# A change to a kernel

A Trainium2 kernel in raw Bass. Each change is traced through the code before it is run; then its result is given, and at the end why.

## The inputs

The reference program's inputs, by name, type and shape:

~~~text
x: float32 [64, 32, 256]
ctx_1024: float32 [64, 257, 256]
L0_xattn_Wq: float32 [256, 256]
L0_xattn_bq: float32 [256]
L0_xattn_Wk: float32 [256, 256]
L0_xattn_bk: float32 [256]
L0_xattn_Wv: float32 [256, 256]
L0_xattn_bv: float32 [256]
L0_xattn_Wo: float32 [256, 256]
L0_xattn_bo: float32 [256]
L0_attn_W_attn: float32 [768, 256]
L0_attn_b_attn: float32 [768]
L0_attn_W_proj: float32 [256, 256]
L0_attn_b_proj: float32 [256]
L0_ffn_router_w: float32 [8, 256]
L0_ffn_router_b: float32 [8]
L0_ffn_expert_w: float32 [8, 256, 256]
L0_ffn_expert_b: float32 [8, 256]
~~~

## The kernel

This version passes the check below. Parts that the changes do not touch are left out, as marked.

~~~python
from contextlib import ExitStack
import concourse.bass as bass
from concourse import mybir
F32 = mybir.dt.float32
BF16 = mybir.dt.bfloat16
I32 = mybir.dt.int32
ALU = mybir.AluOpType
ACT = mybir.ActivationFunctionType
AX = mybir.AxisListType
P = 128
B, LQ, D = 64, 32, 256
LK = 257
# ... lines 13 to 16 left out
G = 4
NG = B // G
T = 4
ROWS = G * T
W = LK + 1
SCALE = 0.25
EPS = 1e-5
SHIFT = 8.0
ROUND = 1.5 * 2.0 ** 23
TOL = 2e-5
GUESS = (-0.0292, -0.0017, -0.1859, 0.264)
ACT_ROWS = (range(4), range(4, 7), range(7, 10))
DVE_ROWS = range(10, 16)
JUNK = 4
SLOW_STEPS = 40
class Tile:
# ... lines 33 to 35 left out
    def plus(self, d):
        return Tile(self.i, self.c + d, self.per)
    def from_two(self):
        return not (isinstance(self.n, int) and self.c < 2)
def normalise(nc, block, x_sb, ident, x_nt, sbuf, psum, sem):
    stats = sbuf("ln_stats", [P, NG, 6])
    mv = sbuf("ln_mv", [P, NG, 2])
    var, inv, root = sbuf("ln_var", [P, NG]), sbuf("ln_inv", [P, NG]), sbuf("ln_root", [P, NG])
# ... lines 44 to 48 left out
    def vector(dve):
        v = nc.vector
        for g in range(NG):
            ins = v.bn_stats(stats[:, g, :], x_sb[:, g, :])
# ... lines 53 to 60 left out
        v.reciprocal(inv[:, :], var[:, :]).then_inc(inv_made, 1)
        dve.wait_ge(root_made, 1)
        dve.wait_ge(inv_made, 1)
        v.tensor_tensor(inv[:, :], root[:, :], root[:, :], ALU.mult).then_inc(dve_ln, 1)
        dve.wait_ge(dve_ln, 4)
        v.tensor_tensor(inv[:, :], inv[:, :], var[:, :], ALU.mult).then_inc(dve_ln, 1)
        dve.wait_ge(dve_ln, 5)
        v.tensor_scalar(inv[:, :], inv[:, :], -0.5, 1.5, ALU.mult, ALU.add).then_inc(dve_ln, 1)
        dve.wait_ge(dve_ln, 6)
        v.tensor_tensor(root[:, :], root[:, :], inv[:, :], ALU.mult).then_inc(dve_ln, 1)
        dve.wait_ge(dve_ln, 7)
        for g in range(NG):
            if g >= 2:
                dve.wait_ge(turned, g - 1)
            v.tensor_scalar(x_n[:, g % 2, :], x_sb[:, g, :], mv[:, g, 0:1], root[:, g:g + 1], ALU.subtract, ALU.mult
                            ).then_inc(normed, 1)
    def scalar(act):
        act.wait_ge(inv_made, 1)
        nc.scalar.activation(root[:, :], inv[:, :], ACT.Sqrt).then_inc(root_made, 1)
# ... lines 80 to 83 left out
    def tensor(pe):
        for g in range(NG):
# ... lines 86 to 88 left out
            for c in range(NC):
                mm = nc.tensor.transpose(turned_ps[:, g % 2, c * P:(c + 1) * P], x_n[:, g % 2, c * P:(c + 1) * P], ident[:, :])
            mm.then_inc(turned, 1)
    return vector, scalar, tensor, kept
def queries(nc, a, x_sb, ident, quad_mask, wk, wv, wo, bk, q_t, vl_dram, row):
    with ExitStack() as ctx:
        sb = lambda name, shape, dt=F32: ctx.enter_context(nc.sbuf_tensor(name, shape, dt))
        sem = lambda name: ctx.enter_context(nc.semaphore(name))
# ... lines 97 to 102 left out
        last = sb("last", [P, NC, B])
# ... lines 104 to 112 left out
        with nc.Block() as block:
            ln_vector, ln_scalar, ln_tensor, ln_kept = normalise(nc, block, x_sb, ident, x_nt, sb, ps, sem)
            @block.sync
            def _(sp):
                sp.dma_start(x_sb[:, :, :], a["x"]).then_inc(x_in, 16)
                sp.dma_start(ident[:, :], a["ident"]).then_inc(c_in, 16)
                sp.dma_start(quad_mask[:, :], a["quad_mask"]).then_inc(c_in, 16)
                for t, name in ((wq, "wq"), (wk, "wk"), (wv, "wv"), (wo, "wo"), (bq, "bq"), (bk, "bk"), (bv, "bv"),
                                (bo, "bo"), (last, "ctx_last")):
                    sp.dma_start(t[:], a[name]).then_inc(w_in, 16)
                sp.wait_ge(widened, 1)
                sp.dma_start(vl_dram, vl_wide[:, :, :]).then_inc(vl_out, 16)
# ... lines 125 to 131 left out
            def _(dve):
# ... lines 133 to 136 left out
                for c in range(NC):
                    ins = nc.vector.tensor_copy(bv_b[:, c, :], bv[:, c:c + 1].to_broadcast([P, P]))
# ... lines 139 to 147 left out
                nc.vector.tensor_tensor(x_sb[:, :, :], x_sb[:, :, :], row[:, :].unsqueeze(1).to_broadcast([P, NG, D]),
# ... lines 149 to 151 left out
            def _(act):
                ln_scalar(act)
                act.wait_ge(prepared, 4)
                for k in range(8):
                    act.wait_ge(q_made, k + 1)
                    m, n = k % 2, k // 2
                    nc.scalar.activation(q_t[:, m, n * 512:(n + 1) * 512], q_ps[:, k % 2, :], ACT.Identity,
                                         bias=bq_s[:, m:m + 1], scale=SCALE).then_inc(q_kept, 1)
            @block.tensor
            def _(pe):
# ... lines 162 to 164 left out
                for c in range(NC):
                    mm = nc.tensor.matmul(last_ps[:, 0:D], last[:, c, :], wv[:, c, :], start=(c == 0), stop=(c == NC - 1))
                mm.then_inc(last_made, 1)
                pe.wait_ge(prepared, 4)
                for c in range(NC):
                    nc.tensor.matmul(row_ps[:, 0:D], bv_b[:, c, :], wo[:, c, :], start=(c == 0), stop=False)
# ... lines 171 to 175 left out
                        pe.wait_ge(q_kept, k - 1)
                    for c in range(NC):
                        mm = nc.tensor.matmul(q_ps[:, k % 2, :], wq[:, c, m * P:(m + 1) * P], x_nt[:, c, n * 512:(n + 1) * 512],
                                              start=(c == 0), stop=(c == NC - 1))
                    mm.then_inc(q_made, 1)
def build(nc, a, out):
    with ExitStack() as kernel_ctx:
        keep = lambda name, shape, dt=F32: kernel_ctx.enter_context(nc.sbuf_tensor(name, shape, dt))
# ... lines 184 to 194 stand in the diff
        wk = sb("wk", [P, NC, D])
        wv = sb("wv", [P, NC, D])
        wo = sb("wo", [P, NC, D])
        bk = sb("bk", [P, NC])
        q_t = sb("q_t", [P, NC, B * LQ])
# ... lines 200 to 209 stand in the diff
        ctx_sb = sb("ctx_sb", [P, 2, G, NC, LK])
        k_t = sb("k_t", [P, 2, NC, W])
        q_bd = sb("q_bd", [P, 2, NC, P])
        v_sb = sb("v_sb", [P, 4, G, 2, D])
        s_sb = sb("s_sb", [P, 4, G, T, W])
        sh_sb = sb("sh_sb", [P, 2, G, T, W])
        a_t = sb("a_t", [P, 2, 2, T * P])
        al_t = sb("al_t", [T, 2, P])
        vl = sb("vl", [T, 2, G, D])
        om = sb("om", [P, 2, NC, T, LQ])
        pair_sum = sb("pair_sum", [P, NC, 2, LQ])
        o_sb = sb("o_sb", [P, 2, NC * P])
        y_sb = sb("y_sb", [P, D])
# ... lines 223 to 229 stand in the diff
        top_sum, above, per_mean, lin = small("top_sum"), small("above"), small("per_mean"), small("lin")
        tau = small("tau")
        low = small("low")
        total, ratio, inv = small("total"), small("ratio"), small("inv")
        count = small("count")
        step_ = small("step_")
        neg4, inv4 = small("neg4", 2), small("inv4", 2)
        f4, d4 = small("f4"), small("d4")
        neg5 = small("neg5", 2)
        weight_sum = small("weight_sum", 2)
        off = small("off")
# ... lines 241 to 247 left out
        vl_in = [sem("vl_in0"), sem("vl_in1")]
        k_made, k_kept = sem("k_made"), sem("k_kept")
        v_made, v_kept = sem("v_made"), sem("v_kept")
        s_made, s_kept, sh_kept = sem("s_made"), sem("s_kept"), sem("sh_kept")
        bd_made = sem("bd_made")
        tau4_made, f4_made, tau5_made = sem("tau4_made"), sem("f4_made"), sem("tau5_made")
        weights_made, a_turned, a_kept = sem("weights_made"), sem("a_turned"), sem("a_kept")
        o_made, o_copied, o_masked = sem("o_made"), sem("o_copied"), sem("o_masked")
# ... lines 256 to 263 stand in the diff
                peeled(c)
            with e.Fori(0, (NG - 4) // 4) as i:
                for c in range(3, 7):
                    step(Tile(i, c), True, True, True, True, True)
            for c in range(NG - 1, NG + 3):
                peeled(c)
        with nc.Block() as block:
            @block.sync
            def _(sp):
# ... lines 273 to 275 left out
                def load_vl(g):
                    with nc.allow_non_contiguous_dma(reason="one row of 1 KiB for each quad"):
                        sp.dma_start(vl[:, g.c % 2], vl_dram[bass.ds(g.n * G, G)].rearrange("b t n -> t b n")
# ... lines 279 to 298 left out
            def _(pool):
                def block_diagonal(n, par, first):
                    if not first:
                        pool.wait_ge(s_made, n * 2 - 2)
                    qv = q_t[:, :, bass.ds(n * LQ, LQ)].unsqueeze(2).to_broadcast([P, NC, T, LQ])
                    mv = quad_mask[:, :].unsqueeze(1).unsqueeze(3).to_broadcast([P, NC, T, LQ])
                    nc.gpsimd.tensor_tensor(q_bd[:, par].rearrange("p c (j q) -> p c j q", j=T), qv, mv,
                                            ALU.mult).then_inc(bd_made, 1)
                def gather_output(g, b):
                    n = g.n * G + b
                    pool.wait_ge(o_copied, n + 1)
                    mv = quad_mask[:, :].unsqueeze(1).unsqueeze(3).to_broadcast([P, NC, T, LQ])
# ... lines 311 to 314 left out
                                            ALU.add).then_inc(o_paired, 1)
                    pool.wait_ge(o_paired, n + 1)
                    if b == 0 and not (g.c < 2 and isinstance(g.n, int)):
                        pool.wait_ge(y_made, g.n - 1)
                    nc.gpsimd.tensor_tensor(o_t[:, g.c % 2, :, b * LQ:(b + 1) * LQ], pair_sum[:, :, 0, :], pair_sum[:, :, 1, :],
                                            ALU.add).then_inc(o_kept, 1)
                    pool.wait_ge(o_kept, n + 1)
                def residual(g):
# ... lines 323 to 330 stand in the diff
                        if outputs:
# ... lines 332 to 337 stand in the diff
                def keys(g, b):
                    n = g.n * G + b
                    if b == 0:
                        pe.wait_ge(ctx_in[g.c % 2], (g.half + 1) * 16)
                    for m in range(NC):
                        if not (g.c == 0 and b == 0):
                            pe.wait_ge(k_kept, n * 2 + (m - 1))
                        for c in range(NC):
                            mm = nc.tensor.matmul(k_ps[:, m, 0:LK], wk[:, c, m * P:(m + 1) * P],
                                                  ctx_sb[:, g.c % 2, b, c, :], start=(c == 0), stop=(c == NC - 1))
                        mm.then_inc(k_made, 1)
                def values(g, b):
# ... lines 350 to 352 left out
                    for j in range(2):
                        for c in range(NC):
                            mm = nc.tensor.matmul(v_ps[:, j * D:(j + 1) * D], ctx_sb[:, g.c % 2, b, c, j * P:(j + 1) * P],
                                                  wv[:, c, :], start=(c == 0), stop=(c == NC - 1))
# ... lines 357 to 368 left out
                def turn(g, b):
                    n = g.n * G + b
                    pe.wait_ge(weights_made, n + 1)
# ... lines 372 to 376 left out
                    for t in range(T):
                        for j in range(2):
                            nc.tensor.transpose(t_ps[:, (j * T + t) * P:(j * T + t + 1) * P],
                                                s_sb[:, g.c % 4, b, t, j * P:(j + 1) * P], ident[:, :])
                    nc.tensor.transpose(o_ps[0:T, D:D + P], s_sb[:, g.c % 4, b, :, LM], ident[:, :]
# ... lines 382 to 398 left out
                def project(g, outputs):
                    pe.wait_ge(o_kept, g.n * G + G)
                    pe.wait_ge(o_copied, g.n * G + G)
                    if outputs:
                        pe.wait_ge(a_kept, g.n * G + G + 1)
                    for c in range(NC):
                        mm = nc.tensor.matmul(o_ps[:, D:2 * D], o_t[:, g.c % 2, c, :], wo[:, c, :],
                                              start=(c == 0), stop=(c == NC - 1))
                    mm.then_inc(y_made, 1)
                def step(k, loads, search, refines, outputs, projects):
                    nxt, old = k.plus(1), k.plus(-2)
                    for b in range(G):
                        if loads:
                            keys(nxt, b)
                        if b and loads:
                            scores(nxt, b - 1, 1)
                        if b == 0 and search:
                            scores(k, G - 1, 1)
                        if outputs:
                            turn(old, b)
                        if loads:
                            values(nxt, b)
                        if b == 0 and projects:
                            project(k.plus(-3), outputs)
                        if outputs:
                            output(old, b)
                        if loads:
                            scores(nxt, b, 0)
                steps(pe, step)
            @block.scalar
            def _(act):
                def keep_keys(g, b):
                    n = g.n * G + b
                    for m in range(NC):
# ... lines 433 to 435 left out
                        nc.scalar.activation(k_t[:, b % 2, m, 0:LK], k_ps[:, m, 0:LK], ACT.Identity, bias=bk[:, m:m + 1],
                                             accum_out=k_t[:, b % 2, m, LK:W]).then_inc(k_kept, 1)
# ... lines 438 to 450 left out
                def keep_projected(g, outputs):
                    act.wait_ge(y_made, g.n + 1)
                    if outputs:
# ... lines 454 to 457 left out
                def keep_scores(g, b, pair):
                    n = g.n * G + b
                    act.wait_ge(s_made, n * 2 + (pair + 1))
                    if b == 0 and pair == 0 and g.from_two():
                        act.wait_ge(tau4_made, g.n - 1)
                    nc.scalar.activation(s_sb[:, g.c % 4, b, 2 * pair:2 * pair + 2, :], s_ps[:, :, 0:W], ACT.Copy
                                         ).then_inc(s_kept, 1)
                    nc.scalar.activation(sh_sb[:, g.c % 2, b, 2 * pair:2 * pair + 2, :], s_ps[:, :, 0:W], ACT.Copy,
                                         bias=SHIFT).then_inc(sh_kept, 1)
                len_act = DVE_ROWS[0]
                def exact_excess(g, rows):
                    for r in rows:
                        if r == 0:
                            act.wait_ge(tau4_made, g.n + 1)
                        if r >= JUNK:
                            act.wait_ge(f4_made, g.n * len_act + (r - JUNK + 1))
                        nc.scalar.activation(junk_a[:, r % JUNK, :], s_sb[:, g.c % 4, r // T, r % T, 0:LK], ACT.Relu,
                                             bias=neg4[:, g.c % 2, r:r + 1], accum_out=f4[:, 0, r:r + 1]).then_inc(f4_made, 1)
                def weights(g, b):
                    if b == 0:
                        act.wait_ge(tau5_made, g.n + 1)
                    for t in range(T):
                        row, r = s_sb[:, g.c % 4, b, t, 0:LK], b * T + t
                        ins = nc.scalar.activation(row, row, ACT.Relu, bias=neg5[:, g.c % 2, r:r + 1],
                                                   accum_out=weight_sum[:, g.c % 2, r:r + 1])
                    ins.then_inc(weights_made, 1)
# ... lines 484 to 491 left out
                def step(k, loads, search, refines, outputs, projects):
                    nxt, last, old = k.plus(1), k.plus(-1), k.plus(-2)
                    for b in range(G):
                        if loads:
                            keep_keys(nxt, b)
                        if b and loads:
                            keep_scores(nxt, b - 1, 1)
                        if b == 0 and search:
                            keep_scores(k, G - 1, 1)
                        if outputs:
                            keep_turned(old, b)
                            if b < G - 1:
                                weights(old, b + 1)
                            keep_output(old, b)
                        if b == 0 and projects:
                            keep_projected(k.plus(-3), outputs)
                        if loads:
                            keep_scores(nxt, b, 0)
                            keep_values(nxt, b)
                        if refines and b < 3:
                            exact_excess(last, ACT_ROWS[b])
                        if refines and b == G - 1:
                            weights(last, 0)
                steps(act, step)
            @block.vector
            def _(dve):
                class Chain:
                    def __init__(self, semaphore, per):
                        self.sem, self.per = semaphore, per
                    def start(self, g):
                        self.g, self.n = g, 0
                    def __call__(self, ins, meanwhile=None):
                        self.n += 1
                        ins.then_inc(self.sem, 1)
                        if meanwhile:
                            meanwhile()
                        dve.wait_ge(self.sem, self.g.n * self.per + self.n)
                    def post(self, ins):
                        self.n += 1
                        ins.then_inc(self.sem, 1)
                    def settle(self, open_=0):
# ... lines 533 to 539 stand in the diff
                        if r % T == 0:
                            dve.wait_ge(s_kept, (g.n * G + r // T) * 2 + 2)
                            dve.sem_inc(dve_waited, 1)
                        ins = v.max(top[:, r, :], s_sb[:, g.c % 4, r // T, r % T, 0:LK])
                        if r == ROWS - 1:
                            ins.then_inc(top_made, 1)
# ... lines 546 to 561 stand in the diff
                    for r in range(ROWS):
                        row = sh_sb[:, g.c % 2, r // T, r % T, 0:LK]
                        if r >= JUNK:
                            newton.settle(JUNK - 1)
                        newton.post(v.scalar_tensor_tensor(junk_v[:, r % JUNK, :], row, t[:, 0, r:r + 1], row, ALU.is_gt,
                                                           ALU.mult, accum_out=total[:, 0, r:r + 1]))
                    newton.settle()
                def newton_round(t, fast, inverse, meanwhile):
                    other = lambda j: lambda: meanwhile(j)
                    newton(v.reciprocal(inv[:, 0, :], t[:, 0, :]), other(0))
                    newton(v.tensor_tensor(ratio[:, 0, :], total[:, 0, :], inv[:, 0, :], ALU.mult), other(1))
                    newton(v.tensor_scalar(count[:, 0, :], ratio[:, 0, :], -0.45, ROUND, ALU.add, ALU.add), other(2))
# ... lines 574 to 592 stand in the diff
                            exact.start(g)
                        if r >= DVE_ROWS[0] + 2:
                            exact.settle(1)
# ... lines 596 to 608 stand in the diff
                        largest(k, range(3 * T, ROWS))
                        dve.wait_ge(top_made, k.n + 1)
                        first_guess(k)
                        newton.start(k)
                        dve.wait_ge(sh_kept, (k.n + 1) * (2 * G))
                        newton(v.tensor_tensor(tau[:, 0, :], tau[:, 0, :], low[:, 0, :], ALU.max))
                        sums_above(k, tau)
                        newton_round(tau, True, inv[:, 0, :], lambda j: exact_excess(last, DVE_ROWS[j:j + 1]) if refines else None)
                        sums_above(k, tau)
                        newton_round(tau, True, inv[:, 0, :], lambda j: largest(nxt, (j,)) if loads and j < T else None)
                        sums_above(k, low)
                    else:
                        if refines:
# ... lines 622 to 653 stand in the diff
                dve.wait_ge(flag_made, 1)
                nc.vector.tensor_copy(flag[:, :], least_all[:, :]).then_inc(flag_made, 1)
                dve.wait_ge(flag_made, 2)
            @block.tensor
            def _(pe):
                pe.wait_ge(least_made, 1)
                nc.tensor.transpose(turned[0:1, 0:P], least[:, :], ident[:, :]).then_inc(flag_turned, 1)
                pe.wait_ge(flag_turned, 1)
def general_cross_attention(nc, a, x_sb, ident, quad_mask, flag, wk, wv, wo, bk, q_t, vl_dram, row):
    with ExitStack() as ctx:
        sb = lambda name, shape, dt=F32: ctx.enter_context(nc.sbuf_tensor(name, shape, dt))
        sem = lambda name: ctx.enter_context(nc.semaphore(name))
        ps = lambda name, shape: ctx.enter_context(nc.psum_tensor(name, shape, F32))
        ctx_sb = sb("g_ctx", [P, G, NC, LK])
        vl = sb("g_vl", [T, G, D])
        k_t = sb("g_k", [P, NC, LK])
        q_bd = sb("g_bd", [P, NC, P])
        v_sb = sb("g_v", [P, 2, D])
        s_sb = sb("g_s", [P, T, LK])
        zeros = sb("g_zeros", [P, LK])
        junk = sb("g_junk", [P, 2, T, LK])
        low, excess, count, inv, neg = (sb(f"g_{n}", [P, T]) for n in ("low", "excess", "count", "inv", "neg"))
# ... lines 676 to 688 left out
        v_made, v_kept, newton, stepped, w_made, turned, a_kept = (sem(f"g_{n}") for n in (
            "v_made", "v_kept", "newton", "stepped", "w_made", "turned", "a_kept"))
        o_made, o_masked, o_kept, y_made, y_kept = (sem(f"g_{n}") for n in ("o_made", "o_masked", "o_kept", "y_made", "y_kept"))
        START, EACH = 3, 4
        with nc.Block() as block:
            def needed(e):
                return e.If(e.value_load(flag[0:1, 0:1], min_val=0, max_val=1) < 1)
            @block.sync
            def _(sp):
                with needed(sp):
                    sp.dma_start(x_sb[:, :, :], a["x"]).then_inc(row_in, 16)
                    with sp.Fori(0, NG) as g:
# ... lines 701 to 704 left out
                        with nc.allow_non_contiguous_dma(reason="one row of 1 KiB for each quad"):
                            sp.dma_start(vl[:, :, :], vl_dram[bass.ds(g * G, G)].rearrange("b t n -> t b n")
# ... lines 707 to 709 left out
            def _(pool):
                with needed(pool):
                    with pool.Fori(0, B) as n:
                        pool.wait_ge(s_made, n)
                        qv = q_t[:, :, bass.ds(n * LQ, LQ)].unsqueeze(2).to_broadcast([P, NC, T, LQ])
                        mv = quad_mask[:, :].unsqueeze(1).unsqueeze(3).to_broadcast([P, NC, T, LQ])
# ... lines 716 to 719 left out
            def _(pe):
                with needed(pe):
                    with pe.Fori(0, NG) as g:
                        pe.wait_ge(loaded, g * 16 + 16)
                        pe.wait_ge(vl_loaded, g * 16 + 16)
                        for b in range(G):
                            n = g * G + b
                            pe.wait_ge(v_kept, n)
                            for m in range(NC):
                                for c in range(NC):
                                    mm = nc.tensor.matmul(kv_ps[:, m, 0:LK], wk[:, c, m * P:(m + 1) * P], ctx_sb[:, b, c, :],
# ... lines 731 to 735 left out
                            for t in range(T):
                                h = slice(64 * (t % 2), 64 * (t % 2) + 64)
                                mm = nc.tensor.matmul(s_ps[:, t, 0:LK], q_bd[h, t // 2, :], k_t[h, t // 2, :],
                                                      start=True, stop=True)
                            mm.then_inc(s_made, 1)
                            for j in range(2):
                                for c in range(NC):
                                    mm = nc.tensor.matmul(kv_ps[:, j, 0:D], ctx_sb[:, b, c, j * P:(j + 1) * P], wv[:, c, :],
# ... lines 744 to 748 left out
                            for t in range(T):
                                for j in range(2):
                                    nc.tensor.transpose(t_ps[:, j, t * P:(t + 1) * P], s_sb[:, t, j * P:(j + 1) * P], ident[:, :])
                            nc.tensor.transpose(o_ps[0:T, D:D + P], s_sb[:, :, LM], ident[:, :]).then_inc(turned, 1)
# ... lines 753 to 766 left out
                        for c in range(NC):
                            mm = nc.tensor.matmul(y_ps[:, 0:D], o_t[:, c, :], wo[:, c, :], start=(c == 0), stop=(c == NC - 1))
# ... lines 769 to 771 left out
            def _(act):
                with needed(act):
                    with act.Fori(0, B) as n:
                        act.wait_ge(k_made, n + 1)
                        for m in range(NC):
                            ins = nc.scalar.activation(k_t[:, m, :], kv_ps[:, m, 0:LK], ACT.Identity, bias=bk[:, m:m + 1])
                        ins.then_inc(k_kept, 1)
                        act.wait_ge(s_made, n + 1)
                        nc.scalar.activation(s_sb[:, :, :], s_ps[:, :, 0:LK], ACT.Copy).then_inc(s_kept, 1)
# ... lines 781 to 787 left out
            def _(dve):
                v = nc.vector
                with needed(dve):
# ... lines 791 to 793 left out
                    v.tensor_tensor(x_sb[:, :, :], x_sb[:, :, :], row[:, :].unsqueeze(1).to_broadcast([P, NG, D]), ALU.add
                                    ).then_inc(row_added, 1)
                    dve.wait_ge(row_added, 1)
                    with dve.Fori(0, NG) as g:
                        for b in range(G):
# ... lines 799 to 801 left out
                            v.tensor_reduce(low[:, :], s_sb[:, :, :], AX.X, ALU.max).then_inc(newton, 1)
                            dve.wait_ge(newton, done + 1)
                            v.tensor_scalar(low[:, :], low[:, :], -1.0, None, ALU.add).then_inc(newton, 1)
                            dve.wait_ge(newton, done + 2)
                            dve.sem_inc(dve_waited, 1)
                            with dve.Fori(0, SLOW_STEPS) as k:
                                at = done + k * EACH + 2
                                for t in range(T):
                                    v.scalar_tensor_tensor(junk[:, 0, t, :], s_sb[:, t, :], low[:, t:t + 1], zeros[:, :],
                                                           ALU.subtract, ALU.max, accum_out=excess[:, t:t + 1])
                                    ins = v.tensor_scalar(junk[:, 1, t, :], s_sb[:, t, :], low[:, t:t + 1], None, ALU.is_gt,
                                                          ALU.add, accum_out=count[:, t:t + 1])
                                ins.then_inc(newton, 1)
                                dve.wait_ge(newton, at + 1)
                                v.tensor_scalar(count[:, :], count[:, :], 1.0, None, ALU.max).then_inc(newton, 1)
                                dve.wait_ge(newton, at + 2)
                                v.reciprocal(inv[:, :], count[:, :]).then_inc(newton, 1)
                                dve.wait_ge(newton, at + 3)
                                v.scalar_tensor_tensor(inv[:, :], excess[:, :], -1.0, inv[:, :], ALU.add, ALU.mult
                                                       ).then_inc(newton, 1)
                                dve.wait_ge(newton, at + 4)
                                v.scalar_tensor_tensor(low[:, :], inv[:, :], 0.0, low[:, :], ALU.max, ALU.add
                                                       ).then_inc(stepped, 1)
                                dve.wait_ge(stepped, n * SLOW_STEPS + k + 1)
                            v.tensor_scalar(neg[:, :], low[:, :], -1.0, None, ALU.mult).then_inc(newton, 1)
                            dve.wait_ge(newton, done + START + EACH * SLOW_STEPS)
                            for t in range(T):
                                ins = v.tensor_scalar(s_sb[:, t, :], s_sb[:, t, :], neg[:, t:t + 1], 0.0, ALU.add, ALU.max)
# ... lines 830 to 832 left out
                            mv = quad_mask[:, :].unsqueeze(1).unsqueeze(3).to_broadcast([P, NC, T, LQ])
                            v.tensor_tensor(om[:, :, :, :], ov, mv, ALU.mult).then_inc(o_masked, 1)
                            dve.wait_ge(o_masked, n + 1)
                            v.tensor_reduce(o_t[:, :, b * LQ:(b + 1) * LQ], om[:, :, :, :].rearrange("p c j q -> p c q j"),
                                            AX.X, ALU.add).then_inc(o_kept, 1)
                            dve.wait_ge(o_kept, n + 1)
                        dve.wait_ge(y_made, g + 1)
                        xt = x_sb[:, bass.ds(g, 1), :].rearrange("p o d -> p (o d)")
# ... lines 841 to 843 left out
def attention_and_experts(nc, a, x_sb, ident, quad_mask, out):
    with ExitStack() as ctx:
        sb = lambda name, shape, dt=F32: ctx.enter_context(nc.sbuf_tensor(name, shape, dt))
        sem = lambda name: ctx.enter_context(nc.semaphore(name))
# ... lines 848 to 864 left out
        q_t, k_t = sb("s_q", [P, 2, NC, P]), sb("s_k", [P, 2, NC, P])
# ... lines 866 to 868 left out
        s_sb = sb("s_s", [P, 2, T * G, LQ])
        top, den, inv = sb("s_top", [P, T * G]), sb("s_den", [P, T * G]), sb("s_inv", [P, T * G])
# ... lines 871 to 912 left out
        def head_mask(n):
            return quad_mask[:, :].unsqueeze(1).unsqueeze(3).to_broadcast([P, n, T, LQ])
        with nc.Block() as block:
# ... lines 916 to 930 left out
            def _(pool):
# ... lines 932 to 939 left out
                def block_diagonal(g):
                    pool.wait_ge(qk_kept, g.n + 1)
                    if g.from_two():
                        pool.wait_ge(s_made, g.n - 1)
                    for c in range(NC):
                        qv = q_t[:, g.c % 2, c, :].rearrange("p (b q) -> p b q", b=G).unsqueeze(2).to_broadcast([P, G, T, LQ])
                        ins = nc.gpsimd.tensor_tensor(q_bd[:, g.c % 2, c].rearrange("p b (j q) -> p b j q", j=T), qv,
                                                      head_mask(G), ALU.mult)
                    ins.then_inc(bd_made, 1)
                def residual_input(g):
                    if g.from_two():
# ... lines 951 to 953 left out
                    xt = x_sb[:, bass.ds(g.n, 1), :].rearrange("p o d -> p (o d)")
                    nc.gpsimd.tensor_tensor(xr[:, g.c % 2, :], xt, row[:, :], ALU.add).then_inc(xr_made, 1)
                def gather_output(g, c):
# ... lines 957 to 965 left out
                    if c == 0 and g.from_two():
# ... lines 967 to 970 left out
                def step(k, prepares, projects, attends, leads, ends):
                    if attends:
                        residual_input(k)
                    if leads:
                        root_of(k.plus(-1))
                    if projects:
                        block_diagonal(k.plus(1))
# ... lines 978 to 982 left out
            def _(pe):
# ... lines 984 to 989 left out
                def turn_first(g):
# ... lines 991 to 993 left out
                    for c in range(NC):
                        mm = nc.tensor.transpose(a_ps[:, c * P:(c + 1) * P], xn1[:, g.c % 2, c * P:(c + 1) * P], ident[:, :])
# ... lines 996 to 1009 left out
                def scores(g):
# ... lines 1011 to 1014 left out
                    for t in range(T):
                        h = slice(64 * (t % 2), 64 * (t % 2) + 64)
                        for b in range(G):
                            at = (t // 2 * G + b) * LQ
                            mm = nc.tensor.matmul(s_ps[:, t % 2, at:at + LQ], q_bd[h, g.c % 2, t // 2, b, :],
                                                  k_t[h, g.c % 2, t // 2, b * LQ:(b + 1) * LQ], start=True, stop=True)
                    mm.then_inc(s_made, 1)
                def turn_probs(g):
                    pe.wait_ge(probs_made, g.n + 1)
                    for t in range(T):
                        mm = nc.tensor.transpose(s_ps[:, t % 2, t // 2 * P:(t // 2 + 1) * P],
                                                 s_sb[:, g.c % 2, t * G:(t + 1) * G, :].rearrange("p b k -> p (b k)"), ident[:, :])
# ... lines 1027 to 1046 left out
                def turn_second(g):
# ... lines 1048 to 1050 left out
                    for c in range(NC):
                        mm = nc.tensor.transpose(c_ps[:, D + c * P:D + (c + 1) * P], xn2[:, g.c % 2, c * P:(c + 1) * P], ident[:, :])
# ... lines 1053 to 1058 left out
                def turn_gates(g, leads):
# ... lines 1060 to 1064 left out
                    nc.tensor.transpose(c_ps[0:E, D:D + P], gate[:, g.c % 2, :], ident[:, :]).then_inc(gate_turned, 1)
# ... lines 1066 to 1077 left out
                def step(k, prepares, projects, attends, leads, ends):
                    nxt, last, done = k.plus(1), k.plus(-1), k.plus(-2)
                    if attends:
                        scores(k)
                    if projects:
                        turn_first(nxt)
# ... lines 1084 to 1110 left out
            def _(act):
# ... lines 1112 to 1136 left out
                def step(k, prepares, projects, attends, leads, ends):
                    nxt, last, done = k.plus(1), k.plus(-1), k.plus(-2)
                    if projects:
                        act.wait_ge(turned1, nxt.n + 1)
                        nc.scalar.activation(xt1[:, nxt.c % 2].rearrange("p c n -> p (c n)"), a_ps[:, 0:D], ACT.Copy).then_inc(kept1, 1)
# ... lines 1142 to 1160 left out
                    if leads:
                        act.wait_ge(turned2, last.n + 1)
# ... lines 1163 to 1166 left out
                    if leads:
                        act.wait_ge(r_top_made, last.n + 1)
# ... lines 1169 to 1172 left out
            def _(dve):
# ... lines 1174 to 1200 left out
                class Chain:
                    def __init__(self, semaphore, per):
                        self.sem, self.per = semaphore, per
                    def start(self, g):
                        self.g, self.n = g, 0
                    def __call__(self, ins):
                        self.n += 1
                        ins.then_inc(self.sem, 1)
                        dve.wait_ge(self.sem, self.g.n * self.per + self.n)
                    def end(self):
                        assert self.n == self.per, self.n
                soft, second, route, total = Chain(softmax, 4), Chain(dve_second, 6), Chain(dve_route, 4), Chain(dve_total, 4)
                def normalise_first(g):
# ... lines 1214 to 1221 left out
                    v.tensor_scalar(xn1[:, g.c % 2, :], xt, mean, root, ALU.subtract, ALU.mult).then_inc(normed1, 1)
# ... lines 1223 to 1245 left out
                def mask_scores(g):
# ... lines 1247 to 1249 left out
                    for u in range(2):
                        for w in range(2):
                            t = 2 * w + u
                            ins = v.tensor_tensor(sv[:, t * G:(t + 1) * G, :],
# ... lines 1254 to 1257 left out
                    v.tensor_tensor(sv, sv, top[:, :].unsqueeze(2).to_broadcast([P, T * G, LQ]), ALU.subtract).then_inc(masked, 1)
                def normalise_probs(g):
# ... lines 1260 to 1263 left out
                    v.tensor_tensor(sv, sv, inv[:, :].unsqueeze(2).to_broadcast([P, T * G, LQ]), ALU.mult).then_inc(probs_made, 1)
                def likeliest(g):
                    dve.wait_ge(l_made, g.n + 1)
                    v.tensor_reduce(r_top[:, :], c_ps[:, D:D + E], AX.X, ALU.max, negate=True).then_inc(r_top_made, 1)
# ... lines 1268 to 1280 left out
                def combine(g, p):
                    at = acc[:, g.c % 2, :]
# ... lines 1283 to 1287 left out
                    for e in (2 * p, 2 * p + 1):
                        ins = v.scalar_tensor_tensor(at, e_ps[:, p % 2, (e % 2) * D:(e % 2 + 1) * D], gate[:, g.c % 2, e:e + 1],
# ... lines 1290 to 1294 left out
                def add_biases(g):
                    dve.wait_ge(eb_made, g.n + 1)
                    at = acc[:, g.c % 2, :]
                    v.tensor_tensor(at, c_ps[:, 0:D], at, ALU.add).then_inc(eb_taken, 1)
                    dve.wait_ge(eb_taken, g.n + 1)
                def step(k, prepares, projects, attends, leads, ends):
                    last, done = k.plus(-1), k.plus(-2)
# ... lines 1302 to 1365 left out
~~~

## The check

Each version is built for the chip and then run in the instruction-level simulator with its race detector on. The run must end, and the outputs must be finite and agree with the reference within bounds. A version can fail by a data race, a semaphore race, a deadlock, NaN or inf, wrong values, a read of memory that it has not written, or a refusal by the build. The simulator fills memory that was never written with NaN and refuses most reads of bytes that still belong to an earlier tile.

## Change 1, to the kernel above

~~~diff
--- before.py
+++ after.py
@@ -184,11 +184,11 @@
         x_sb = keep("x_sb", [P, NG, D])
         ident = keep("ident", [P, P])
         quad_mask = keep("quad_mask", [P, T])
-        ok = keep("ok", [P, ROWS])
+        miss = keep("miss", [P, ROWS])
         flag = keep("flag", [1, 1], I32)
-        cross_attention(nc, a, x_sb, ident, quad_mask, ok, flag)
+        cross_attention(nc, a, x_sb, ident, quad_mask, miss, flag)
         attention_and_experts(nc, a, x_sb, ident, quad_mask, out)
-def cross_attention(nc, a, x_sb, ident, quad_mask, ok, flag):
+def cross_attention(nc, a, x_sb, ident, quad_mask, miss, flag):
     with ExitStack() as ctx:
         sb = lambda name, shape, dt=F32: ctx.enter_context(nc.sbuf_tensor(name, shape, dt))
         sem = lambda name: ctx.enter_context(nc.semaphore(name))
@@ -200,10 +200,10 @@
         vl_dram = nc.dram_tensor("last_values", [B, T, D], F32, kind="Internal").ap()
         row = sb("row", [P, D])
         queries(nc, a, x_sb, ident, quad_mask, wk, wv, wo, bk, q_t, vl_dram, row)
-        fast_cross_attention(nc, a, x_sb, ident, quad_mask, ok, wk, wv, wo, bk, q_t, vl_dram)
-        raise_flag(nc, ident, ok, flag)
+        fast_cross_attention(nc, a, x_sb, ident, quad_mask, miss, wk, wv, wo, bk, q_t, vl_dram)
+        raise_flag(nc, ident, miss, flag)
         general_cross_attention(nc, a, x_sb, ident, quad_mask, flag, wk, wv, wo, bk, q_t, vl_dram, row)
-def fast_cross_attention(nc, a, x_sb, ident, quad_mask, ok, wk, wv, wo, bk, q_t, vl_dram):
+def fast_cross_attention(nc, a, x_sb, ident, quad_mask, miss, wk, wv, wo, bk, q_t, vl_dram):
     with ExitStack() as ctx:
         sb = lambda name, shape, dt=F32: ctx.enter_context(nc.sbuf_tensor(name, shape, dt))
         sem = lambda name: ctx.enter_context(nc.semaphore(name))
@@ -223,7 +223,7 @@
         o_t = sb("o_t", [P, 2, NC, P])
         junk_v = sb("junk_v", [P, JUNK, LK], BF16)
         junk_x = sb("junk_x", [P, 2, LK], BF16)
-        zero = sb("zero", [P, 1])
+        zero, one = sb("zero", [P, 1]), sb("one", [P, 1])
         junk_a = sb("junk_a", [P, JUNK, LK], BF16)
         small = lambda name, n=1, dt=F32: sb(name, [P, n, ROWS], dt)
         top = sb("top", [P, ROWS, 8])
@@ -256,8 +256,9 @@
         o_paired, o_kept = sem("o_paired"), sem("o_kept")
         y_made, y_copied, y_kept = sem("y_made"), sem("y_copied"), sem("y_kept")
         top_made, dve_first, d4_made = sem("top_made"), sem("dve_first"), sem("d4_made")
+        pool_first = sem("pool_first")
         dve_waited = sem("dve_waited")
-        dve_newton, dve_guess, dve_exact, dve_out = (sem(n) for n in ("dve_newton", "dve_guess", "dve_exact", "dve_out"))
+        dve_newton, dve_guess, dve_exact, checked = (sem(n) for n in ("dve_newton", "dve_guess", "dve_exact", "checked"))
         def steps(e, step):
             peeled = lambda c: step(Tile(0, c), *(0 <= c + d < NG for d in (1, 0, -1, -2, -3)))
             for c in range(-1, 3):
@@ -323,8 +324,30 @@
                     pool.wait_ge(y_copied, g.n + 1)
                     xt = x_sb[:, bass.ds(g.n, 1), :].rearrange("p o d -> p (o d)")
                     nc.gpsimd.tensor_tensor(xt, y_sb[:, :], xt, ALU.add).then_inc(y_kept, 1)
+                def refine(g):
+                    pool.wait_ge(f4_made, (g.n + 1) * DVE_ROWS[0])
+                    pool.wait_ge(dve_exact, (g.n + 1) * len(DVE_ROWS))
+                    pool.wait_ge(tau4_made, g.n + 1)
+                    nc.gpsimd.tensor_tensor(d4[:, 0, :], f4[:, 0, :], one[:, 0:1].to_broadcast([P, ROWS]), ALU.subtract
+                                            ).then_inc(d4_made, 1)
+                    pool.wait_ge(d4_made, g.n * 2 + 1)
+                    nc.gpsimd.tensor_tensor(d4[:, 0, :], d4[:, 0, :], inv4[:, g.c % 2, :], ALU.mult).then_inc(d4_made, 1)
+                    pool.wait_ge(d4_made, g.n * 2 + 2)
+                    if g.from_two():
+                        pool.wait_ge(weights_made, (g.n - 1) * G)
+                    nc.gpsimd.tensor_tensor(neg5[:, g.c % 2, :], neg4[:, g.c % 2, :], d4[:, 0, :], ALU.subtract).then_inc(tau5_made, 1)
+                def check_sums(g):
+                    at = g.n * 3
+                    pool.wait_ge(weights_made, g.n * G + G)
+                    nc.gpsimd.tensor_tensor(off[:, 0, :], weight_sum[:, g.c % 2, :], one[:, 0:1].to_broadcast([P, ROWS]), ALU.subtract
+                                            ).then_inc(checked, 1)
+                    pool.wait_ge(checked, at + 1)
+                    nc.gpsimd.tensor_tensor(off[:, 0, :], off[:, 0, :], off[:, 0, :], ALU.mult).then_inc(checked, 1)
+                    pool.wait_ge(checked, at + 2)
+                    nc.gpsimd.tensor_tensor(miss[:, :], off[:, 0, :], miss[:, :], ALU.add).then_inc(checked, 1)
+                    pool.wait_ge(checked, at + 3)
                 def step(k, loads, search, refines, outputs, projects):
-                    nxt, old = k.plus(1), k.plus(-2)
+                    nxt, last, old = k.plus(1), k.plus(-1), k.plus(-2)
                     for b in range(G):
                         if loads:
                             block_diagonal(nxt.n * G + b, b % 2, nxt.c == 0 and b < 2)
@@ -332,6 +355,13 @@
                             gather_output(old, b)
                         if b == 0 and projects:
                             residual(k.plus(-3))
+                        if b == 2 and refines:
+                            refine(last)
+                        if b == 3 and outputs:
+                            check_sums(old)
+                nc.gpsimd.memset(miss[:, :], 0.0)
+                nc.gpsimd.memset(one[:, :], 1.0).then_inc(pool_first, 1)
+                pool.wait_ge(pool_first, 1)
                 steps(pool, step)
             @block.tensor
             def _(pe):
@@ -533,7 +563,7 @@
                         dve.wait_ge(self.sem, self.g.n * self.per + (self.n - open_))
                     def end(self):
                         assert self.n == self.per, self.n
-                newton, guess, exact, result = Chain(dve_newton, 3 * ROWS + 32), Chain(dve_guess, 9), Chain(dve_exact, len(DVE_ROWS)), Chain(dve_out, 3)
+                newton, guess, exact = Chain(dve_newton, 3 * ROWS + 30), Chain(dve_guess, 9), Chain(dve_exact, len(DVE_ROWS))
                 v = nc.vector
                 def largest(g, rows):
                     for r in rows:
@@ -546,16 +576,21 @@
                 def first_guess(g):
                     guess.start(g)
                     eighth, largest_ = top[:, :, 7], top[:, :, 0]
-                    sums = s_sb[:, g.c % 4, :, :, LK].rearrange("p b t -> p (b t)")
-                    guess(v.tensor_reduce(top_sum[:, 0, :], top[:, :, :], AX.X, ALU.add))
-                    guess(v.scalar_tensor_tensor(above[:, 0, :], eighth, -8.0, top_sum[:, 0, :], ALU.mult, ALU.add))
-                    guess(v.tensor_scalar(low[:, 0, :], top_sum[:, 0, :], 8 * SHIFT - 1, 0.125, ALU.add, ALU.mult))
-                    guess(v.scalar_tensor_tensor(low[:, 0, :], largest_, SHIFT - 1, low[:, 0, :], ALU.add, ALU.max))
-                    guess(v.scalar_tensor_tensor(per_mean[:, 0, :].rearrange("p (b t) -> p b t", t=T), s_sb[:, g.c % 4, :, :, LK], -1.0 / LK,
-                                                 eighth.rearrange("p (b t) -> p b t", t=T), ALU.mult, ALU.add))
-                    guess(v.tensor_scalar(lin[:, 0, :], per_mean[:, 0, :], GUESS[3], GUESS[1], ALU.mult, ALU.add))
-                    guess(v.tensor_tensor(lin[:, 0, :], lin[:, 0, :], above[:, 0, :], ALU.mult))
-                    guess(v.scalar_tensor_tensor(lin[:, 0, :], per_mean[:, 0, :], GUESS[2], lin[:, 0, :], ALU.mult, ALU.add))
+                    guess.post(v.tensor_reduce(top_sum[:, 0, :], top[:, :, :], AX.X, ALU.add))
+                    guess.post(v.scalar_tensor_tensor(per_mean[:, 0, :].rearrange("p (b t) -> p b t", t=T), s_sb[:, g.c % 4, :, :, LK], -1.0 / LK,
+                                                      eighth.rearrange("p (b t) -> p b t", t=T), ALU.mult, ALU.add))
+                    guess.settle(1)
+                    guess.post(v.scalar_tensor_tensor(above[:, 0, :], eighth, -8.0, top_sum[:, 0, :], ALU.mult, ALU.add))
+                    guess.settle(1)
+                    guess.post(v.tensor_scalar(lin[:, 0, :], per_mean[:, 0, :], GUESS[3], GUESS[1], ALU.mult, ALU.add))
+                    guess.post(v.tensor_scalar(low[:, 0, :], top_sum[:, 0, :], 8 * SHIFT - 1, 0.125, ALU.add, ALU.mult))
+                    guess.settle(1)
+                    guess.post(v.tensor_tensor(above[:, 0, :], lin[:, 0, :], above[:, 0, :], ALU.mult))
+                    guess.settle(1)
+                    guess.post(v.scalar_tensor_tensor(low[:, 0, :], largest_, SHIFT - 1, low[:, 0, :], ALU.add, ALU.max))
+                    guess.settle(1)
+                    guess.post(v.scalar_tensor_tensor(lin[:, 0, :], per_mean[:, 0, :], GUESS[2], above[:, 0, :], ALU.mult, ALU.add))
+                    guess.settle()
                     guess(v.scalar_tensor_tensor(tau[:, 0, :], lin[:, 0, :], GUESS[0] + SHIFT, eighth, ALU.add, ALU.add))
                     guess.end()
                 def sums_above(g, t):
@@ -574,19 +609,16 @@
                     newton(v.tensor_scalar(count[:, 0, :], count[:, 0, :], -ROUND, 1.0, ALU.add, ALU.max), other(3))
                     newton(v.reciprocal(inverse, count[:, 0, :]), other(4))
                     newton(v.scalar_tensor_tensor(ratio[:, 0, :], total[:, 0, :], -1.0, inverse, ALU.add, ALU.mult), other(5))
-                    newton(v.tensor_tensor(low[:, 0, :], low[:, 0, :], ratio[:, 0, :], ALU.max), other(6))
                     if fast:
-                        newton(v.tensor_tensor(step_[:, 0, :], ratio[:, 0, :], tau[:, 0, :], ALU.subtract), other(7))
-                        newton(v.scalar_tensor_tensor(inv[:, 0, :], step_[:, 0, :], 0.25, count[:, 0, :], ALU.mult, ALU.mult))
-                        newton(v.tensor_tensor(inv[:, 0, :], inv[:, 0, :], step_[:, 0, :], ALU.mult))
-                        newton(v.tensor_tensor(inv[:, 0, :], inv[:, 0, :], ratio[:, 0, :], ALU.add))
-                        newton(v.tensor_tensor(tau[:, 0, :], inv[:, 0, :], low[:, 0, :], ALU.max))
-                def check_sums(g):
-                    dve.wait_ge(weights_made, g.n * G + G)
-                    result.start(g)
-                    result(v.tensor_scalar(off[:, 0, :], weight_sum[:, g.c % 2, :], 1.0, None, ALU.subtract))
-                    result(v.tensor_tensor(off[:, 0, :], off[:, 0, :], off[:, 0, :], ALU.mult))
-                    result(v.scalar_tensor_tensor(ok[:, :], off[:, 0, :], TOL * TOL, ok[:, :], ALU.is_le, ALU.mult))
+                        newton.post(v.tensor_tensor(step_[:, 0, :], ratio[:, 0, :], tau[:, 0, :], ALU.subtract))
+                        newton.post(v.tensor_tensor(low[:, 0, :], low[:, 0, :], ratio[:, 0, :], ALU.max))
+                        meanwhile(6)
+                        newton.settle(1)
+                        newton(v.scalar_tensor_tensor(inv[:, 0, :], step_[:, 0, :], 0.25, count[:, 0, :], ALU.mult, ALU.mult), other(7))
+                        newton(v.tensor_tensor(inv[:, 0, :], inv[:, 0, :], step_[:, 0, :], ALU.mult), other(8))
+                        newton(v.tensor_tensor(tau[:, 0, :], inv[:, 0, :], ratio[:, 0, :], ALU.add), other(9))
+                    else:
+                        newton(v.tensor_tensor(low[:, 0, :], low[:, 0, :], ratio[:, 0, :], ALU.max), other(6))
                 def exact_excess(g, rows):
                     for r in rows:
                         if r == DVE_ROWS[0]:
@@ -596,13 +628,6 @@
                         exact.post(v.scalar_tensor_tensor(junk_x[:, r % 2, :], s_sb[:, g.c % 4, r // T, r % T, 0:LK],
                                                           neg4[:, g.c % 2, r:r + 1], zero[:, 0:1].to_broadcast([P, LK]), ALU.add,
                                                           ALU.max, accum_out=f4[:, 0, r:r + 1]))
-                def refine(g):
-                    dve.wait_ge(f4_made, (g.n + 1) * DVE_ROWS[0])
-                    exact.settle()
-                    exact.end()
-                    v.scalar_tensor_tensor(d4[:, 0, :], f4[:, 0, :], -1.0, inv4[:, g.c % 2, :], ALU.add, ALU.mult).then_inc(d4_made, 1)
-                    dve.wait_ge(d4_made, g.n + 1)
-                    v.tensor_tensor(neg5[:, g.c % 2, :], neg4[:, g.c % 2, :], d4[:, 0, :], ALU.subtract).then_inc(tau5_made, 1)
                 def step(k, loads, search, refines, outputs, projects):
                     nxt, last, old = k.plus(1), k.plus(-1), k.plus(-2)
                     if search:
@@ -622,32 +647,30 @@
                             exact_excess(last, DVE_ROWS)
                         if loads:
                             largest(nxt, range(T))
-                    if refines:
-                        refine(last)
                     if search:
                         newton_round(low, False, inv4[:, k.c % 2, :], lambda j: largest(nxt, (T + j,)) if loads and j < T else None)
                         v.tensor_scalar(neg4[:, k.c % 2, :], low[:, 0, :], -1.0, SHIFT, ALU.mult, ALU.add).then_inc(tau4_made, 1)
                         newton.end()
                     elif loads:
                         largest(nxt, range(T, 2 * T))
-                    if outputs:
-                        check_sums(old)
                     if loads:
                         largest(nxt, range(2 * T, 3 * T))
-                v.memset(ok[:, :], 1.0)
                 v.memset(zero[:, :], 0.0).then_inc(dve_first, 1)
                 dve.wait_ge(dve_first, 1)
                 steps(dve, step)
-def raise_flag(nc, ident, ok, flag):
+def raise_flag(nc, ident, miss, flag):
     with ExitStack() as ctx:
         sb = lambda name, shape, dt=F32: ctx.enter_context(nc.sbuf_tensor(name, shape, dt))
         sem = lambda name: ctx.enter_context(nc.semaphore(name))
+        ok, ok_made = sb("ok", [P, ROWS]), sem("ok_made")
         least, least_all = sb("least", [P, 1]), sb("least_all", [1, 1])
         turned = ctx.enter_context(nc.psum_tensor("flag_ps", [P, 512], F32))
         least_made, flag_turned, flag_made = sem("least_made"), sem("flag_turned"), sem("flag_made")
         with nc.Block() as block:
             @block.vector
             def _(dve):
+                nc.vector.tensor_scalar(ok[:, :], miss[:, :], TOL * TOL, None, ALU.is_le).then_inc(ok_made, 1)
+                dve.wait_ge(ok_made, 1)
                 nc.vector.tensor_reduce(least[:, :], ok[:, :], AX.X, ALU.min).then_inc(least_made, 1)
                 dve.wait_ge(flag_turned, 1)
                 nc.vector.tensor_reduce(least_all[:, :], turned[0:1, 0:P], AX.X, ALU.min).then_inc(flag_made, 1)
~~~

### Trace

1. The diff, in order.
 - `ok` becomes `miss` [P, 16] in `build` and the signatures.
 - `one` [P, 1] and semaphore `pool_first` are added, and `dve_out` becomes `checked`.
 - Pool gains `refine(g)` (reads `f4`, `inv4`, `neg4`; writes `d4`, `neg5`), `check_sums(g)` (reads `weight_sum`; writes `off`, `miss`) and two memsets.
 - Vector: the newton constant goes from 3*ROWS+32 to 3*ROWS+30, `result` goes, `first_guess` is reordered, and `newton_round` drops one max.
 - Vector: `refine`, `check_sums` and the memset of `ok` go.
 - `raise_flag` computes a local `ok` from `miss` on Vector.

2. Newton count. The opening max is 1 and three `sums_above` give 48. A fast round has 6 calls, 2 posts and 3 calls, 11 in all; two make 22. The slow round has 7. The sum is 48+30 = 78, the new constant. `newton.end()` holds.

3. `first_guess` posts: 1 `top_sum`, 2 `per_mean`, 3 `above`, 4 `lin`, 5 `low`, 6 `above`, 7 `low`, 8 `lin`, 9 `tau`. Before 3, `settle(1)` waits for 1. Before 4 it waits for 2. Before 6 it waits for 4, so `lin` and `above` are ready. Before 7 it waits for 5, and before 8 for 6. A full settle precedes 9. The count is 9 and every read-after-write has a wait, one of the cures that the Trainium skill's VectorE page gives even on one engine.

4. Fast round tail. `step_` and `low` are posted and `settle(1)` waits for `step_`; `inv` then reads `step_` and `count`. The next call waits for everything, `low` included. `meanwhile(6)` to `meanwhile(9)` give empty slices of `DVE_ROWS[j:j+1]` (six rows) or fail `j < T`. Nothing is issued twice.

5. Does dropping the max with `low` in `tau` harm values? `tau` is now `ratio` plus a non-negative square, and `low` still keeps the best bound for the last sums. A poorer start can only cost accuracy. Rows with |sum-1| too large give `miss` > TOL*TOL, so `ok` = 0 and the general path runs. `miss` adds squares over 16 tiles, which is stricter than the old per-tile test and errs toward the same fallback.

6. Pool operands. All new instructions are `tensor_tensor` or memset on fp32 SBUF tiles, with no PSUM. `one` and `miss` are set first, and `pool_first` is on the second memset. Each Pool core runs its share in order over the same partitions, and the wait follows. `nc.gpsimd.memset(miss...)` precedes any `check_sums`. This closes.

7. Pool `refine(g)` reads. `f4_made >= 10(g+1)` matches ACT's 10 rows a tile. `dve_exact >= 6(g+1)` matches six posts a tile. `tau4_made >= g+1` covers `neg4` and the `inv4` written before it. For `d4_made`, values 2g+1 and 2g+2 match two increments. `neg5[g%2]` is overwritten only after `weights_made >= 4(g-1)`, which means tile g-2 is finished.

8. `check_sums(g)`: three `checked` per tile, `at = g.n*3`. `weight_sum[g%2]` is next written by `weights(g+2, 0)` after `tau5_made >= g+3`. Pool posts that in its step g+3, after `check_sums(g)` of step g+2. Ordered.

9. Deadlock? Pool stops in step k at b == 2 for ACT's rows of b = 0..2 and Vector's six rows. ACT at b == 2 needs scores of (nxt, 2), whose `block_diagonal` is issued before `refine`. Vector's rows need `sh_kept` of tile k, posted at ACT's b == 0. ACT waits for `tau5_made` only at b == 3. Pool's `check_sums(old)` needs `weights(old, 3)`, issued by ACT at b == 2. No cycle.

10. `junk_x`: the old full `exact.settle()` is gone, so row 14's write of slot 0 may be unsettled. The later newton instructions are issued after it and waited for before the next tile's row 10. Vector is strict FIFO, so that closes.

11. `f4` is one buffer. Its reader moved from Vector to Pool: `nc.gpsimd.tensor_tensor(d4[:, 0, :], f4[:, 0, :], ...)`. Who stops the next tile's writes until that read is over? ACT writes rows 0..9 of tile k in step k+1. In step k at b == 3 it already ran `weights(last, 0)`, waiting for `tau5_made >= k`, which is Pool's `refine(k-1)`. ACT is ordered.

12. Vector writes `f4` columns 10..15 of tile k in its step k+1. `exact_excess` has no wait of its own beyond `exact.settle(1)`, from row 12 on. Middle trip, k = 7: in step 8, `dve.wait_ge(sh_kept, (k.n + 1) * (2 * G))` needs 72. The last of these comes from ACT's `keep_scores(k, G - 1, 1)` in step 8 at b == 0, after ACT waited for `tau5_made >= 7` in step 7. So `refine(6)` has finished. First trip: step 2 writes tile 1, and ACT's step 1 waited for `tau5_made >= 1`. Closed too.

13. Last trip. At k = 16 the flags are loads = False, search = False, refines = True. Vector takes the `else` branch and calls `exact_excess(last, DVE_ROWS)` for tile 15 at once. The earlier read is Pool's `refine(14)` in step 15 at b == 2. Vector's last foreign waits are in its step 15: `s_kept`, and `sh_kept >= 128`. The latter comes from ACT's step 15, b == 0, which has only waited for `tau5_made >= 14`, so it covers `refine(13)`.

14. Can another path order it? The score behind that increment needs PE and Pool's `block_diagonal` of tile 15, issued in Pool's step 14, before `refine(14)`. The rest of Vector's step 15 waits on `dve_newton`, `dve_guess`, `dve_exact` and `top_made`, all its own. `largest(nxt, ...)` is skipped since loads is False. The removed Vector `refine(14)` used to sit between, as did its `d4_made` wait. Nothing now joins Pool's read of `f4` (columns 10..15) to Vector's write of column 10 in step 16.

15. How near in time? Pool can start `refine(14)` once `dve_exact` is 90, in the first newton round of Vector's step 15; Vector then has 32 more sums and a slow round. The read would normally be over by then, so values are probably right. The ordering is only by timing.

16. Other buffers Pool now reads: `neg4[k%2]` and `inv4[k%2]` are rewritten in Vector's step k+2, always a search step, behind `sh_kept` and so behind `tau5_made >= k+1`. `raise_flag` reads `miss` in a later Block; its `ok` is written and waited for through `ok_made`.

17. Ranking. Counts, legality, initialisation and progress all close. The remaining fault is the write-after-read on `f4` at the drain step 16: Vector's `exact_excess(15)` against Pool's `refine(14)`. It is missing on every schedule as an ordering, though a physical overlap is unlikely. A detector that follows semaphore order would be expected to report a data race there.

Verdict before the run: it fails with a data race (chance of passing: 27 in 100).

### Result

The version failed with a data race.

~~~text
RaceCondition: Single-core race (core 0)
READ(neg4) without proper synchronization with prior op WRITE(neg4) which is DVE instruction #1818, but this READ is only synchronized with DVE instructions through #1817.
Prior Instruction I-6582 : DVE TensorScalarPtr wait:S[dve_newton]>=1248 out=[dt.float32@neg4_set+16:[[32, 128], [1, 16]]] in=[dt.float32@low_set:[[16, 128], [1, 16]], -1, 8] op0=AluOpType.mult reverse0=False op1=AluOpType.add reverse1=False apply_transpose=False is_tensor_scalar_addr=False is_scalar_tensor_tensor=False is_tensor_tensor_scan=False negate_second_output=False  update:S[tau4_made]++1
Current Instruction I-6583 : DVE TensorScalarPtr out=[dt.bfloat16@junk_x_set:[[514, 128], [1, 257]], dt.float32@f4_set+10:[[16, 128], [1, 1]]] in=[dt.float32@s_sb_set+14964:[[16512, 128], [1, 257]], dt.float32@neg4_set+26:[[32, 128], [1, 1]], dt.float32@zero_set:[[1, 128], [0, 257]]] op0=AluOpType.add reverse0=False op1=AluOpType.max reverse1=False apply_transpose=False is_tensor_scalar_addr=False is_scalar_tensor_tensor=True is_tensor_tensor_scan=False negate_second_output=False  update:S[dve_exact]++1
~~~

## Trying a fix

The message names Vector's own read-after-write on `neg4`: I-6582, #1818, writes columns 16 to 31 and increments `tau4_made`; I-6583 reads column 26, yet Vector is synchronized only through #1817. The prior instruction's wait, 1248 = 16 * 78, places it in tile 15. In step 15 `loads` is False, so no `largest` follows; step 16 takes the `else` and calls `exact_excess(last, DVE_ROWS)` at once. The removed `check_sums(old)` waited on later `dve_out` increments, which covered the write. Vector needs `tau4_made` at 16 there. Earlier tiles have newton waits in between. The same call has the `f4` gap of trace steps 13 and 14, so it also needs `tau5_made` at 15. Waiting in this branch leaves the ordered steps alone.

~~~diff
--- before.py
+++ after.py
@@ -645,4 +645,6 @@
                     else:
                         if refines:
+                            dve.wait_ge(tau4_made, last.n + 1)
+                            dve.wait_ge(tau5_made, last.n)
                             exact_excess(last, DVE_ROWS)
                         if loads:
~~~

`tau4_made` reaches 16 only when the last `neg4` write completes, and `tau5_made` reaches 15 only after `refine(14)` has read `f4`. That refine needs `dve_exact` at 90, posted in Vector's step 15, so no cycle forms. The sixteenth `tau5_made` needs `dve_exact` at 96, hence comes after the new wait. What remains is an unseen fault in the drain or in values, since the run stopped before the flag and the outputs. Chance of passing: 85 in 100.

The patched version passed the check.

The passing run shows the reported race cleared, and by the code only the `tau4_made` wait covers that write, since no wait of `refine(14)` needs that write; the patched version was not run on a chip. The patch cures it, with both waits only in the `else` branch. The `tau5_made` wait closes the `f4` gap of steps 13 and 14 by the code, but no run tested it alone. It gives up the overlap of the last `exact_excess` with Pool's `refine(14)`. No edit of change 1 is taken back.

## Why change 1 failed

The deciding rule is that a same-engine read-after-write on Vector needs a wait or an explicit drain; a semaphore is one of the cures that the Trainium skill's VectorE page gives. That page measured a `[P,1]` statistic, used as the next op's scalar operand, read stale in every trial. On a chip row 10 would likely take tile 13's value. `miss` might then raise the general path and rescue the output (not run).

The trace in hindsight. The race was forecast at the right instruction but over another buffer: `f4` between Pool and Vector, where the message names `neg4` within Vector. Step 13 came nearest by reaching the right call, `exact_excess` for tile 15 in step 16, but nobody asked there who had just written its `neg4` operand. Step 17 is false: "The remaining fault is the write-after-read on `f4`"; the read of `neg4` was also unordered, and is what was reported. Step 16 tested `neg4` only for overwriting under Pool. Step 14 looked at the removed `refine(14)`; the cover for `neg4` was the removed `check_sums(13)`. Step 15 names only one of the waits: `refine(14)` also needs `f4_made` at 150 from ACT, so `dve_exact` at 90 alone does not let it start. The `f4` gap follows from the code, but the message does not show it. The recounted sums, 78, 72, 90 and 128, hold.

To carry over. When a block with waits leaves an engine, check each write that remains there against the later accesses that those waits ordered, on the same engine too and in peeled steps as well as in the loop, scalar operands included, since the removed waits may have been the only ones that covered it.
